# Deeper probability buffering in both attentions with value products grouped by two key tiles, paid for by packed value tiles and shared scratch buffers

A Trainium2 kernel in raw Bass, reviewed for correctness before it was run.

## The reference

~~~python
import numpy as np
import jax
import jax.numpy as jnp
def _softmax(x, axis=-1):
    return jax.nn.softmax(x, axis=axis)
def _gelu(x):
    return jax.nn.gelu(x, approximate=True)
def _silu(x):
    return jax.nn.silu(x)
def _sigmoid(x):
    return jax.nn.sigmoid(x)
def _layernorm(x, axis=-1, eps=1e-05):
    m = jnp.mean(x, axis=axis, keepdims=True)
    v = jnp.var(x, axis=axis, keepdims=True)
    return (x - m) / jnp.sqrt(v + eps)
def _scatter_add(tgt, idx, src, axis=0):
    return tgt.at[idx].add(src)
def _segment_sum(src, seg, n):
    return jax.ops.segment_sum(src, seg, n)
kernel_name = 'mk_conv_attn_hybrid_d2_conv_nhwc384_r4_0fae6f'
def setup_inputs(seed: int=0):
    np.random.seed(seed)
    _w = jnp.asarray
    def _rec_inputs():
        import jax
        import jax.numpy as jnp
        _gk = jax.random.key(seed)
        x = -0.0005963 + 1.001 * jax.random.normal(jax.random.fold_in(_gk, 1), (8, 32, 32, 96), jnp.float32)
        return x
    x = _rec_inputs()
    def _L0_conv_setup():
        import jax, jax.numpy as jnp
        import numpy as np
        B, H, W, C = (8, 32, 32, 96)
        NH, HD = (6, 16)
        SCALE = HD ** (-0.5)
        def _get_rel_pos(rel_pos, q_size, k_size):
            coords = jnp.arange(q_size)[:, None] - jnp.arange(k_size)[None, :] + (k_size - 1)
            return rel_pos[coords]
        key = jax.random.key(seed)
        ks = jax.random.split(key, 7)
        return {'x': jax.random.normal(ks[0], (B, H, W, C), jnp.float32), 'qkv_w': jax.random.normal(ks[1], (C, 3 * C), jnp.float32) * 0.02, 'qkv_b': jax.random.normal(ks[2], (3 * C,), jnp.float32) * 0.02, 'proj_w': jax.random.normal(ks[3], (C, C), jnp.float32) * 0.02, 'proj_b': jax.random.normal(ks[4], (C,), jnp.float32) * 0.02, 'rel_pos_h': jax.random.normal(ks[5], (2 * H - 1, HD), jnp.float32) * 0.02, 'rel_pos_w': jax.random.normal(ks[6], (2 * W - 1, HD), jnp.float32) * 0.02}
    _L0_conv_all = _L0_conv_setup()
    _L0_conv_in = {k: v for k, v in _L0_conv_all.items() if k in ('qkv_w', 'qkv_b', 'proj_w', 'proj_b', 'rel_pos_h', 'rel_pos_w')}
    del _L0_conv_all
    def _L1_attn_setup():
        import jax, jax.numpy as jnp
        import numpy as np
        import math
        B, T, N_EMBD, N_HEAD = (4, 1024, 96, 6)
        HEAD_DIM = N_EMBD // N_HEAD
        key = jax.random.key(seed)
        k1, k2, k3 = jax.random.split(key, 3)
        x = jax.random.normal(k1, (B, T, N_EMBD), dtype=jnp.float32)
        w_attn = jax.random.normal(k2, (N_EMBD, 3 * N_EMBD), dtype=jnp.float32) * 0.02
        w_proj = jax.random.normal(k3, (N_EMBD, N_EMBD), dtype=jnp.float32) * 0.02
        return {'x': x, 'w_attn': w_attn, 'w_proj': w_proj}
    _L1_attn_all = _L1_attn_setup()
    _L1_attn_in = {k: v for k, v in _L1_attn_all.items() if k in ('w_attn', 'w_proj')}
    del _L1_attn_all
    def _L1_ffn_setup():
        import jax, jax.numpy as jnp
        import numpy as np
        NUM_EXPERTS = 4
        TOP_K = 2
        DIM = 96
        HID = 4 * DIM
        key = jax.random.key(seed)
        ks = jax.random.split(key, 5)
        B, S = (16, 512)
        scale_in = 1.0 / np.sqrt(DIM)
        scale_hid = 1.0 / np.sqrt(HID)
        return {'x': jax.random.normal(ks[0], (B, S, DIM), dtype=jnp.float32), 'gate_w': jax.random.normal(ks[1], (DIM, NUM_EXPERTS), dtype=jnp.float32) * scale_in, 'gate_b': jnp.zeros((NUM_EXPERTS,), dtype=jnp.float32), 'w1': jax.random.normal(ks[2], (NUM_EXPERTS, DIM, HID), dtype=jnp.float32) * scale_in, 'b1': jnp.zeros((NUM_EXPERTS, HID), dtype=jnp.float32), 'w2': jax.random.normal(ks[3], (NUM_EXPERTS, HID, DIM), dtype=jnp.float32) * scale_hid, 'b2': jnp.zeros((NUM_EXPERTS, DIM), dtype=jnp.float32)}
    _L1_ffn_all = _L1_ffn_setup()
    _L1_ffn_in = {k: v for k, v in _L1_ffn_all.items() if k in ('gate_w', 'gate_b', 'w1', 'b1', 'w2', 'b2')}
    del _L1_ffn_all
    return {'x': x, 'L0_conv_qkv_w': _L0_conv_in['qkv_w'], 'L0_conv_qkv_b': _L0_conv_in['qkv_b'], 'L0_conv_proj_w': _L0_conv_in['proj_w'], 'L0_conv_proj_b': _L0_conv_in['proj_b'], 'L0_conv_rel_pos_h': _L0_conv_in['rel_pos_h'], 'L0_conv_rel_pos_w': _L0_conv_in['rel_pos_w'], 'L1_attn_w_attn': _L1_attn_in['w_attn'], 'L1_attn_w_proj': _L1_attn_in['w_proj'], 'L1_ffn_gate_w': _L1_ffn_in['gate_w'], 'L1_ffn_gate_b': _L1_ffn_in['gate_b'], 'L1_ffn_w1': _L1_ffn_in['w1'], 'L1_ffn_b1': _L1_ffn_in['b1'], 'L1_ffn_w2': _L1_ffn_in['w2'], 'L1_ffn_b2': _L1_ffn_in['b2']}
def reference(x, L0_conv_qkv_w, L0_conv_qkv_b, L0_conv_proj_w, L0_conv_proj_b, L0_conv_rel_pos_h, L0_conv_rel_pos_w, L1_attn_w_attn, L1_attn_w_proj, L1_ffn_gate_w, L1_ffn_gate_b, L1_ffn_w1, L1_ffn_b1, L1_ffn_w2, L1_ffn_b2):
    import jax
    import jax.numpy as jnp
    def _L0_conv_ref(x, qkv_w, qkv_b, proj_w, proj_b, rel_pos_h, rel_pos_w):
        import jax, jax.numpy as jnp
        import numpy as np
        B, H, W, C = (8, 32, 32, 96)
        NH, HD = (6, 16)
        SCALE = HD ** (-0.5)
        def _get_rel_pos(rel_pos, q_size, k_size):
            coords = jnp.arange(q_size)[:, None] - jnp.arange(k_size)[None, :] + (k_size - 1)
            return rel_pos[coords]
        b, h, w, c = x.shape
        hw = h * w
        qkv = x.reshape(b, hw, c) @ qkv_w + qkv_b
        qkv = qkv.reshape(b, hw, 3, NH, HD).transpose(2, 0, 3, 1, 4)
        qkv = qkv.reshape(3, b * NH, hw, HD)
        q, k, v = (qkv[0], qkv[1], qkv[2])
        attn = jnp.einsum('bqd,bkd->bqk', q * SCALE, k)
        Rh = _get_rel_pos(rel_pos_h, h, h)
        Rw = _get_rel_pos(rel_pos_w, w, w)
        r_q = q.reshape(b * NH, h, w, HD)
        rel_h = jnp.einsum('bhwc,hkc->bhwk', r_q, Rh)
        rel_w = jnp.einsum('bhwc,wkc->bhwk', r_q, Rw)
        attn = attn.reshape(b * NH, h, w, h, w) + rel_h[:, :, :, :, None] + rel_w[:, :, :, None, :]
        attn = attn.reshape(b * NH, hw, hw)
        attn = jax.nn.softmax(attn, axis=-1)
        out = jnp.einsum('bqk,bkd->bqd', attn, v)
        out = out.reshape(b, NH, h, w, HD).transpose(0, 2, 3, 1, 4).reshape(b, h, w, c)
        return out @ proj_w + proj_b
    def _L1_attn_ref(x, w_attn, w_proj):
        import jax, jax.numpy as jnp
        import numpy as np
        import math
        B, T, N_EMBD, N_HEAD = (4, 1024, 96, 6)
        HEAD_DIM = N_EMBD // N_HEAD
        b, t, c = x.shape
        qkv = x @ w_attn
        q, k, v = jnp.split(qkv, 3, axis=-1)
        q = q.reshape(b, t, N_HEAD, HEAD_DIM)
        k = k.reshape(b, t, N_HEAD, HEAD_DIM)
        v = v.reshape(b, t, N_HEAD, HEAD_DIM)
        scale = 1.0 / math.sqrt(HEAD_DIM)
        att = jnp.einsum('bqhd,bkhd->bhqk', q, k) * scale
        causal = jnp.tril(jnp.ones((t, t), dtype=bool))
        att = jnp.where(causal[None, None], att, jnp.finfo(att.dtype).min)
        att = jax.nn.softmax(att, axis=-1)
        out = jnp.einsum('bhqk,bkhd->bqhd', att, v).reshape(b, t, c)
        return out @ w_proj
    def _L1_ffn_ref(x, gate_w, gate_b, w1, b1, w2, b2):
        import jax, jax.numpy as jnp
        import numpy as np
        NUM_EXPERTS = 4
        TOP_K = 2
        DIM = 96
        HID = 4 * DIM
        scores = jnp.einsum('bsd,de->bse', x, gate_w) + gate_b
        probs = jax.nn.softmax(scores, axis=-1)
        topk_vals, topk_idx = jax.lax.top_k(probs, TOP_K)
        mask = jnp.sum(jax.nn.one_hot(topk_idx, NUM_EXPERTS, dtype=probs.dtype), axis=-2)
        masked = probs * mask
        masked = masked / (jnp.sum(masked, axis=-1, keepdims=True) + 1e-09)
        h = jax.nn.gelu(jnp.einsum('bsd,edh->ebsh', x, w1) + b1[:, None, None, :], approximate=False)
        y = jnp.einsum('ebsh,ehd->ebsd', h, w2) + b2[:, None, None, :]
        out = jnp.einsum('bse,ebsd->bsd', masked, y)
        return out
    def _gn(v, G=32, eps=1e-05):
        B_, H_, W_, C_ = v.shape
        g = v.reshape(B_, H_, W_, G, C_ // G)
        m = jnp.mean(g, axis=(1, 2, 4), keepdims=True)
        s = jnp.var(g, axis=(1, 2, 4), keepdims=True)
        return ((g - m) / jnp.sqrt(s + eps)).reshape(v.shape)
    def _ln_c(v, eps=1e-06):
        m = jnp.mean(v, axis=-1, keepdims=True)
        s = jnp.var(v, axis=-1, keepdims=True)
        return (v - m) / jnp.sqrt(s + eps)
    def _ln_t(v, eps=1e-05):
        m = jnp.mean(v, axis=-1, keepdims=True)
        s = jnp.var(v, axis=-1, keepdims=True)
        return (v - m) / jnp.sqrt(s + eps)
    def _to_tokens(v):
        B_, H_, W_, C_ = v.shape
        return v.reshape(B_, H_ * W_, C_)
    def _from_tokens(t, like):
        return t.reshape(like.shape)
    x = x + _L0_conv_ref(_gn(x), L0_conv_qkv_w, L0_conv_qkv_b, L0_conv_proj_w, L0_conv_proj_b, L0_conv_rel_pos_h, L0_conv_rel_pos_w)
    t = _to_tokens(x)
    t = t + _L1_attn_ref(_ln_t(t), L1_attn_w_attn, L1_attn_w_proj)
    t = t + _L1_ffn_ref(_ln_t(t), L1_ffn_gate_w, L1_ffn_gate_b, L1_ffn_w1, L1_ffn_b1, L1_ffn_w2, L1_ffn_b2)
    x = _from_tokens(t, x)
    return x
_drawn_inputs = setup_inputs
def setup_inputs(seed=0):
    import zlib
    import numpy as np
    out = dict(_drawn_inputs(seed))
    spreads = {'L1_ffn_gate_b': (0.0, 0.1), 'L1_ffn_b1': (0.0, 0.1), 'L1_ffn_b2': (0.0, 0.1)}
    factors = {'L0_conv_qkv_w': 6.966,
     'L0_conv_qkv_b': 3.371,
     'L0_conv_proj_w': 5.133,
     'L0_conv_rel_pos_h': 8.0,
     'L0_conv_rel_pos_w': 8.0,
     'L1_attn_w_attn': 4.666,
     'L1_attn_w_proj': 4.416}
    for name, (base, spread) in spreads.items():
        noise = np.random.default_rng([zlib.crc32(name.encode()), seed]).standard_normal(out[name].shape)
        drawn = base * np.exp(spread * noise) if base else spread * noise
        out[name] = jnp.asarray(drawn.astype(out[name].dtype))
    for name, factor in factors.items():
        out[name] = (out[name] * factor).astype(out[name].dtype)
    return out
~~~

## The kernel before

This version passed the check below.

Parts that the change does not touch are left out, as marked.

~~~python
from contextlib import ExitStack
import concourse.bass as bass
from concourse import mybir
F32 = mybir.dt.float32
F32R = mybir.dt.float32r
BF16 = mybir.dt.bfloat16
ALU = mybir.AluOpType
ACT = mybir.ActivationFunctionType
AX = mybir.AxisListType.X
B, HS, WS, C = 8, 32, 32, 96
T = HS * WS
NH, HD = 6, 16
P = 128
NT = T // P
HALF = 512
NC = T // HALF
PAIRS = NH // 2
NE, HID = 4, 384
HJ = HID // P
GROUP = C // 32
SCALE = HD ** -0.5
BIG = 1.0e30
WIN = 2 * HS - 1
GN_EPS, LN_EPS, GATE_EPS = 1e-5, 1e-5, 1e-9
REL_STEP = 4
REL_FILLS = HS // (2 * REL_STEP)
ATT_FILLS = NH * NT
Q_SLOTS = (0, 0, 1, 1, 0, 2)
K_SLOTS = (0, 1, 0, 1, 2, 0)
C_ID, C_GRP, C_TIE, C_S1, C_S2, C_END = 0, 128, 224, 240, 241, 242
STAGES = ("p_gn", "p_qkv0", "gn", "attn1", "p_rel", "lead", "turn", "last_turn", "attn0", "qkv0", "attn0b", "norm", "mix")
LEAD = 6
QKV_AT = 2 * NT + 2
# ... lines 34 to 37 left out
MAX_STEPS = {"attn0": max_steps(0, range(2, NH)), "attn1": max_steps(1, range(2, NH)), "lead": max_steps(0, range(2))}
PER_PAIR = [len(MAX_STEPS[s]) // (PAIRS - 1) for s in ("attn0", "attn1")]
LEAD_EARLY = 8
MAXES = [("max", i) for i in range(2 * NT)]
# ... lines 42 to 45 left out
MIX = seq("gate gates u0 u1 R0 d0 H0 L0 H1 L1 v0 u2 d1 v1 ln den R1 u3 d2 u4 H2 L2 u5 res H3 d3 nrm L3 u6 d4 d5 tr R2 H4 L4 q0 q1 lev V0 "
# ... lines 47 to 67 left out
_ATT = {"attn0": 1, "attn1": 1}
_PROJ = {"norm": 1, "next_mix": 1}
_DEN = {"turn": 1, "next_mix": 1}
_GN = {"p_gn": 1, "gn": 1}
_QKV0 = {"p_qkv0": 1, "qkv0": 1}
_LEVELS = {"p_qkv0": 2, "qkv0": 2, "next_mix": 2}
_NORMS = {**_GN, **_PROJ}
INCS = {
# ... lines 76 to 108 left out
START = 2
# ... lines 110 to 122 left out
PER = {s: total(s, "body") for s in INCS}
# ... lines 124 to 129 left out
    if kind == "second":
        return here
    if kind == "last":
        return here + total(sem, "second") + (B - 3) * PER[sem] + total(sem, "pre")
    return it * PER[sem] + (total(sem, "second") - PER[sem] + here)
def att_t(layer, n):
    return ("attn0b", n - QKV_AT) if layer == 0 and n >= QKV_AT else (f"attn{layer}", n)
def att_m(layer, p):
    return ("attn1", p - 1) if layer else ("attn0", p - 1) if p else ("lead", 0)
def next_layer0(it):
    return kind_of(it) in ("first", "second", "body")
def next_lead(it):
    return kind_of(it) != "last"
def t_slot(stage, n):
    return n % 2
def s_bank(stage, n):
    return n % 2
def q_from(layer, kt):
    return kt * P if layer else 0
def build(nc, x_tok, x_t, consts, hots, masks, w_qkv0, b_qkv0, w_p0, b_p0, rel_h, rel_w, w_qkv1, w_p1, gate_w, gate_b,
          w1, b1, w2, b2, out):
    with ExitStack() as ctx:
        def sb(name, shape, dt=F32):
            return ctx.enter_context(nc.sbuf_tensor(name, shape, dt))
        def ps(name, shape):
            return ctx.enter_context(nc.psum_tensor(name, shape, F32))
        sems = {n: ctx.enter_context(nc.semaphore(n)) for n in INCS}
# ... lines 157 to 200 left out
        const_in = ctx.enter_context(nc.semaphore("const_in"))
        setup = ctx.enter_context(nc.semaphore("setup"))
        first_in = ctx.enter_context(nc.semaphore("first_in"))
        ones_set = ctx.enter_context(nc.semaphore("ones_set"))
        first_x = ctx.enter_context(nc.semaphore("first_x"))
# ... lines 206 to 208 left out
        ident_b = sb("ident_b", [P, P], BF16)
        mask_q = sb("mask_q", [P, P], BF16)
        mask_k = sb("mask_k", [P, P], BF16)
        wqkv = [sb("wqkv0", [C + 1, 3 * C]), sb("wqkv1", [C, 3 * C])]
        wp = [sb("wp0", [C + 1, C]), sb("wp1", [C, C])]
        gw = sb("gw", [C + 1, NE])
        w1s = sb("w1s", [C + 1, NE * HID])
        w2s = sb("w2s", [P, NE * HJ, C])
        b2s = sb("b2s", [C, NE])
        relf = sb("relf", [C, 2, WIN])
        relr = sb("relr", [C, 2, WIN])
        rell = sb("rell", [C, 2, WIN], BF16)
        relt = sb("relt", [C, 2, WIN], BF16)
        x0 = sb("x0", [P, NT, C])
        x1 = sb("x1", [P, NT, C])
        x2 = sb("x2", [P, NT, C])
        xn_tok = sb("xn_tok", [P, NT, C])
        xnt = sb("xnt", [C + 1, T])
        xg = sb("xg", [C + 1, T])
        xf = sb("xf", [C + 1, T])
        split = sb("split", [C, 2, 3, T], BF16)
        resid = sb("resid", [C, T])
        qr = sb("qr", [C + 1, NH, T], BF16)
        kr = sb("kr", [C + 1, NH, T], BF16)
        qa = sb("qa", [P, NH, T], BF16)
        ka = sb("ka", [P, NH, T], BF16)
        qb = sb("qb", [C + 1, NH, T], F32R)
        kb = sb("kb", [C + 1, NH, T], F32R)
        qb_raw, kb_raw = qb[:, :, :].bitcast(F32), kb[:, :, :].bitcast(F32)
        vs = [sb(f"v{l}", [P, NT, NH, 2 * HD]) for l in (0, 1)]
        probs = sb("probs", [P, 4, T])
        wide = qb[0:C, 0:4, :]
        mx = [sb(f"mx{l}", [P, 2, 2 * NT, NC]) for l in (0, 1)]
        mrow = sb("mrow", [P, 2, 2 * NT])
        negm = [sb("negr", [2 * NT, 2, P], F32R), sb("negb", [2 * NT, 2, P], BF16)]
        negm_raw = [negm[0][:, :, :].bitcast(F32), negm[1]]
        ot = sb("ot", [P, PAIRS, HALF])
        au = sb("au", [C, T])
        lb = sb("lb", [C, T])
        il = sb("il", [C, T])
        att = sb("att", [C + 1, T])
        hbuf = probs
        yts = (xg[0:C, :], att[0:C, :])
        res_of = (resid, il)
        gs6 = sb("gs6", [C, 2, 6])
        gsm = sb("gsm", [C, 16])
        gst = sb("gst", [C, 2])
        gm = sb("gm", [C, 8])
        st6 = sb("st6", [P, NT, 6])
        sm = sb("sm", [P, 12, NT])
        g4 = sb("g4", [P, 5, NT, NE])
        g16 = sb("g16", [P, 2, NT, NE, NE])
        gden = sb("gden", [P, 4, NT])
        psT = ps("psT", [P, 2, T])
        psS = ps("psS", [P, 2, HALF])
        psOM = ps("psOM", [P, 2, HALF])
        psO, psM = psOM[:, 0, :], psOM[:, 1, :]
        scr = nc.dram_tensor("scr", [C, 2, 3, T], BF16).ap()
        scr32 = nc.dram_tensor("scr32", [C, 4, T], F32).ap()
        scr_d = scr.rearrange("(h d) s l t -> d s l h t", d=HD)
        scr1 = nc.dram_tensor("scr1", [C, 2, 3, T], BF16).ap()
        scr1_d = scr1.rearrange("(h d) s l t -> d s l h t", d=HD)
        scr32_d = scr32.rearrange("(h d) s t -> d s h t", d=HD)
        loads = [
            (au[0:2 * HS, :], hots), (probs[:, 0, 0:2 * P], masks), (wqkv[1][:, :], w_qkv1),
# ... lines 274 to 283 left out
        def _(sp):
            for sem in sems.values():
                sp.sem_inc(sem, START)
            sp.dma_start(xg[0:C, :], x_t[0]).then_inc(first_x, 16)
# ... lines 288 to 291 left out
            def fill_slots(dst, src_d, s, slots, heads, done):
                for n, l in enumerate(slots):
                    sp.dma_start(dst[n * HD:(n + 1) * HD, heads, :], src_d[:, s, l, heads]).then_inc(done, 16)
            def gather(it, layer, p):
                sp.wait_ge(o_free, upto("o_free", it, f"attn{layer}", p + 1))
                for hh in range(2):
                    for c in range(NC):
                        h, j = 2 * p + hh, 32 * (2 * hh + c)
                        rows, cols = slice(h * HD, (h + 1) * HD), slice(c * HALF, (c + 1) * HALF)
                        sp.dma_start(au[rows, cols], ot[j:j + HD, p, :]).then_inc(au_in, 16)
                        sp.dma_start(lb[rows, cols], ot[j + HD:j + 2 * HD, p, :]).then_inc(au_in, 16)
            def spill_levels(it, st):
                sp.wait_ge(lvl3, upto("lvl3", it, st, 1))
                sp.dma_start(scr[:, 0], split[:, 0]).then_inc(spill_q, 16)
                sp.wait_ge(lvl3, upto("lvl3", it, st, 2))
                sp.dma_start(scr[:, 1], split[:, 1]).then_inc(spill_k, 16)
                sp.wait_ge(spill_q, upto("spill_q", it, st, 16))
                fill_slots(qr, scr_d, 0, Q_SLOTS, slice(0, NH), qr_in)
            def spill_wide(it, st):
                sp.wait_ge(wide3, upto("wide3", it, st, 1))
# ... lines 312 to 316 left out
            def operands0(heads):
                fill_slots(qa, scr_d, 0, Q_SLOTS[:4], heads, ab_in)
                fill_slots(ka, scr_d, 1, K_SLOTS[:4], heads, ab_in)
                for n in range(2):
                    rows = slice(64 + n * HD, 64 + (n + 1) * HD)
                    sp.dma_start(qb_raw[rows, heads, :], scr32_d[:, n, heads]).then_inc(ab_in, 16)
                    sp.dma_start(kb_raw[rows, heads, :], scr32_d[:, 3 - n, heads]).then_inc(ab_in, 16)
            def slots1(it):
                sp.wait_ge(lvl3, upto("lvl3", it, "mix", 1))
                sp.dma_start(scr1[:, 0], split[:, 0]).then_inc(spill_q, 16)
                sp.wait_ge(lvl3_k1, upto("lvl3_k1", it, "mix", 1))
                sp.dma_start(scr1[:, 1], split[:, 1]).then_inc(spill_k, 16)
                sp.wait_ge(spill_q, upto("spill_q", it, "mix", 16))
                sp.wait_ge(rel_full, upto("rel_full", it, "mix", incs("rel_full", "mix", kind_of(it))))
# ... lines 331 to 342 left out
            def attention0(it, row):
                sp.wait_ge(t_free, upto("t_free", it, "attn0", 0))
                sp.dma_start(x0[:, :, :], x_tok[row]).then_inc(x0_in, 16)
                gather(it, 0, 0)
# ... lines 347 to 381 left out
        def _(pe):
            mm = nc.tensor.matmul
            def take_t(it, stage, n):
                pe.wait_ge(t_free, upto("t_free", it, stage, n - 1))
                return psT[:, t_slot(stage, n), :]
            def take_mixed(it, stage, what):
# ... lines 388 to 393 left out
                else:
                    pe.wait_ge(t_free, upto("t_free", it, stage, len(until) - act))
                return psT[:, t_slot(stage, n), :]
            def qk(layer, o, s):
# ... lines 398 to 409 left out
            def bias(it, stage, g):
# ... lines 411 to 422 left out
                if stage == "p_rel":
                    for u in range(2):
                        pe.wait_ge(rel_free, upto("rel_free", it, stage, max(2 * g + u - 1, 0)))
                        for i in range(REL_STEP):
                            products(u, i)
# ... lines 428 to 451 left out
            def attention(it, layer):
                st, v = f"attn{layer}", vs[layer]
                def scores(p, kt, hh, between):
                    h, q0, ks = 2 * p + hh, q_from(layer, kt), slice(kt * P, (kt + 1) * P)
                    ts, n = att_t(layer, (p * NT + kt) * 2 + hh)
# ... lines 457 to 461 left out
                    for c in range(NC):
                        a, b = max(q0, c * HALF), (c + 1) * HALF
                        if a < b:
# ... lines 465 to 467 left out
                            else:
                                last = mm(o[:, a:b], kr[:, h, ks], qr[:, h, a:b], start=True, stop=a != q0)
                                if a == q0:
                                    last = mm(o[:, a:a + P], ident_b[:, :], mask_k[:, :], start=False, stop=True)
                        if c == NC - 1:
                            last.then_inc(t_full, 1)
                        between()
                def values(p, kt):
                    q0 = q_from(layer, kt)
                    if kt == 0:
                        if layer == 1 and p == 0:
                            pe.wait_ge(y_free, upto("y_free", it, st, 0))
                        pe.wait_ge(o_free, upto("o_free", it, st, p))
                    for hh in range(2):
                        ts, n = att_t(layer, (p * NT + kt) * 2 + hh)
                        pe.wait_ge(t_free, upto("t_free", it, ts, n + 1))
                        for c in range(NC):
                            a, j = max(q0, c * HALF), 32 * (2 * hh + c)
                            if a >= (c + 1) * HALF:
                                continue
                            end = NT if layer == 0 else (c + 1) * HALF // P
                            last = mm(psO[j:j + 2 * HD, a - c * HALF:HALF], v[:, kt, 2 * p + hh, :],
                                      probs[:, (2 * kt + hh) % 4, a:(c + 1) * HALF], start=kt == 0, stop=kt == end - 1)
                        last.then_inc(p_used, 1)
                n = PER_PAIR[layer]
                lead = layer == 1 and next_lead(it)
                if layer == 1:
                    pe.wait_ge(l1_in, upto("l1_in", it, "attn1", 0))
                    for fill in range(LEAD):
                        max_scores(it, st, fill)
                for p in range(PAIRS):
                    next_q = layer == 0 and p == 1 and next_layer0(it)
                    skip = LEAD if layer == 1 and p == 0 else 0
                    ahead = [(st, f) for f in range(p * n + skip, (p + 1) * n)] if p + 1 < PAIRS else []
                    if lead and p:
                        early = range(LEAD_EARLY) if p == 1 else range(LEAD_EARLY, len(MAX_STEPS["lead"]))
# ... lines 504 to 511 left out
                            max_scores(it, stage, fill)
                        sent[0] = until
                    if layer == 0:
                        pe.wait_ge(negmax_in, upto("negmax_in", it, st, 16 * p))
                    else:
                        pe.wait_ge(negmax_in, upto("negmax_in", it, st, 16 * p))
                    for kt in range(NT):
                        for hh in range(2):
                            scores(p, kt, hh, between)
                        if kt >= 1:
                            values(p, kt - 1)
                        between()
                        if kt == 0 and next_q:
                            next_qkv(it, "qkv0")
                        if kt == 0 and layer == 1 and p == 1 and next_layer0(it):
                            group_means(it, "gn")
                        if kt == NT - 2 and p + 1 < PAIRS:
                            transpose_max(it, layer, p + 1)
                        elif kt == NT - 2 and lead:
                            transpose_max(it, 0, 0)
                        if layer == 0 and p == PAIRS - 1 and it is not None:
                            if kt == 1:
                                res_norm(it)
                            elif kt == NT - 2:
                                tr_norm(it)
                    values(p, NT - 1)
            def res_norm(it):
                pe.wait_ge(att_ready, upto("att_ready", it, "turn", 1))
                for b in range(NC):
                    pe.wait_ge(s_free, upto("s_free", it, "norm", b - 1))
                    for i in range(4):
                        t = 4 * b + i
                        last = mm(psS[:, b, i * C:(i + 1) * C], att[0:C, t * P:(t + 1) * P], wp[1][:, :], start=True,
                                  stop=True)
                    last.then_inc(s_full, 1)
            def tr_norm(it):
                pe.wait_ge(xn_tok_ready, upto("xn_tok_ready", it, "norm", 1))
                for b in range(NC):
                    pe.wait_ge(s_free, upto("s_free", it, "norm", b + 1))
                    for i in range(4):
                        last = mm(psS[0:C, b, i * P:(i + 1) * P], xn_tok[:, 4 * b + i, :], ident, is_transpose=True,
                                  start=True, stop=True)
                    last.then_inc(s_full, 1)
# ... lines 555 to 660 left out
            def first_rows(it, st):
                fs = fills(st, kind_of(it))
                reduced = len([f for f in fs[:fs.index(("max", 2 * NT - 1)) + 1] if not by_act(f)])
                pe.wait_ge(t_free, upto("t_free", it, st, reduced))
                o = take_mixed(it, st, ("tmax", 0))
                mm(o[0:2 * NT, 0:P], mrow[:, 0, :], ident, is_transpose=True, start=True, stop=True).then_inc(t_full, 1)
            def group_means(it, st):
                pe.wait_ge(gstat, upto("gstat", it, st, 1))
                mm(psM[0:C, 256:258], group, gst[:, :], start=True, stop=True).then_inc(gsum_full, 1)
            def next_qkv(it, st):
                pe.wait_ge(xnt_gn, upto("xnt_gn", it, "gn" if st == "qkv0" else "p_gn", 1))
# ... lines 672 to 721 left out
        def _(act):
            A = nc.scalar.activation
            def rstd_guess(it, stage, v, lnv, y):
                act.wait_ge(var_ready, upto("var_ready", it, stage, 1))
                A(lnv, v, ACT.Ln).then_inc(ln_var, 1)
                act.wait_ge(ln_var, upto("ln_var", it, stage, 1))
                A(y, lnv, ACT.Exp, scale=-0.5).then_inc(rs0, 1)
            def exp_table():
                nc.scalar.preload_act_table_set("natural_log_exp_and_others")
            def levels_a(it, stage, layer, s):
                n = s if layer == 0 else fills(stage, kind_of(it)).index(("qk", s))
                if s == 0:
                    act.wait_ge(spill_q, upto("spill_q", it, stage, 0))
                    act.wait_ge(spill_k, upto("spill_k", it, stage, 0))
                act.wait_ge(t_full, upto("t_full", it, stage, n + 1))
                A(split[:, s, 0, :], psT[0:C, t_slot(stage, n), :], ACT.Copy, scale=(1.0, SCALE)[s]).then_inc(lvl1, 1)
            def keep_values(it, stage, layer, b):
                n = 2 + b if stage == "p_qkv0" else fills(stage, kind_of(it)).index(("val" if layer else "val0", b))
                act.wait_ge(t_full, upto("t_full", it, stage, n + 1))
                A(vs[layer][:, 4 * b:4 * b + 4, :, 0:HD],
                  psT[:, t_slot(stage, n), 0:4 * C].rearrange("p (t h d) -> p t h d", t=4, h=NH),
                  ACT.Copy).then_inc(ta_free, 1)
            def levels_b(it, stage, layer, s):
                if stage == "qkv0":
                    act.wait_ge(r_free, upto("r_free", it, stage, s + 1))
                else:
                    freed = s + 1
                    if layer == 1:
                        fs = fills(stage, kind_of(it))
                        freed = len([f for f in fs[:fs.index(("qk", s)) + 1] if not by_act(f)])
                    act.wait_ge(t_free, upto("t_free", it, stage, freed))
                A(split[:, s, 1, :], res_of[s][0:C, :], ACT.Copy).then_inc(lvl2, 1)
            def levels_c(it, stage, s):
                act.wait_ge(lvl1, upto("lvl1", it, stage, s + 1))
                A(wide[:, 2 * s, :], split[:, s, 0, :], ACT.Copy)
                act.wait_ge(lvl3, upto("lvl3", it, stage, s + 1))
                A(wide[:, 2 * s + 1, :], split[:, s, 2, :], ACT.Copy).then_inc(wide3, 1)
            def neg_max(it, layer, p):
                ms, n = att_m(layer, p)
                act.wait_ge(m_full, upto("m_full", it, ms, n + 1))
                act.wait_ge(negmax_in, upto("negmax_in", it, ms, 16 * max(p - 2, 0) if layer else 0))
                A(negm[layer][:, p % 2, :], psM[0:2 * NT, 0:P], ACT.Copy, scale=-1.0).then_inc(m_free, 1)
                act.wait_ge(m_free, upto("m_free", it, ms, n + 1))
                row = (qb_raw, qr)[layer][C:C + 1, 2 * p:2 * p + 2, :]
                act.dma_start(row.rearrange("o h (t q) -> o (h t) q", q=P),
                              negm_raw[layer][:, p % 2, :]).then_inc(negmax_in, 16)
            def first_negated(it, st):
# ... lines 769 to 771 left out
                act.wait_ge(negmax_in, upto("negmax_in", it, st, 0))
                A(negm[1][:, 0, :], psT[0:2 * NT, t_slot(st, fill), 0:P], ACT.Copy, scale=-1.0).then_inc(ta_free, 1)
                act.wait_ge(ta_free, upto("ta_free", it, st, len([f for f in fs[:fill + 1] if by_act(f)])))
                act.dma_start(qr[C:C + 1, 0:2, :].rearrange("o h (t q) -> o (h t) q", q=P),
                              negm[1][:, 0, :]).then_inc(negmax_in, 16)
            def attention(it, layer):
                st = f"attn{layer}"
                def evacuate(p):
                    if layer == 0 and p == 0 and it is not None:
                        act.wait_ge(att_ready, upto("att_ready", it, "attn0", 0))
                    act.wait_ge(p_used, upto("p_used", it, st, 2 * NT * (p + 1)))
                    act.wait_ge(au_in, upto("au_in", it, st, 0))
                    A(ot[:, p, :], psO, ACT.Copy).then_inc(o_free, 1)
                if layer == 1:
                    exp_table()
                for p in range(PAIRS):
                    next_q = layer == 0 and next_layer0(it)
                    for kt in range(NT):
                        for hh in range(2):
                            n = (p * NT + kt) * 2 + hh
                            ts, m = att_t(layer, n)
                            act.wait_ge(t_full, upto("t_full", it, ts, m + 1))
                            act.wait_ge(p_used, upto("p_used", it, st, max(n - 3, 0)))
                            q0 = q_from(layer, kt)
                            A(probs[:, n % 4, q0:T], psT[:, t_slot(ts, m), q0:T], ACT.Exp).then_inc(t_free, 1)
                        if kt == 0 and p >= 1:
                            evacuate(p - 1)
                        if next_q and p == 1 and kt == 0:
                            for s in range(2):
                                levels_a(it, "qkv0", 0, s)
                        if kt == NT - 2 and p + 1 < PAIRS:
                            neg_max(it, layer, p + 1)
                        elif kt == NT - 2 and layer == 1 and next_lead(it):
                            neg_max(it, 0, 0)
                        if kt == 2 and p == 1 and layer == 1 and next_layer0(it):
                            rstd_guess(it, "gn", gm[:, 3:4], gm[:, 4:5], gm[:, 5:6])
                        if kt == 2 and p == 0 and layer == 0 and it is not None:
                            den(it, "turn")
                        if layer == 0 and p == PAIRS - 1 and it is not None and kt == 2:
                            rstd_guess(it, "norm", sm[:, 5, :], sm[:, 6, :], sm[:, 7, :])
                        if next_q and p == 1 and kt in (1, 2):
# ... lines 813 to 818 left out
            def den(it, stage):
                act.wait_ge(au_in, upto("au_in", it, stage, 0))
                act.wait_ge(lvl3, upto("lvl3", it, stage, 0))
                A(il[:, :], lb[:, :], ACT.Ln).then_inc(lnl, 1)
                act.wait_ge(lnl, upto("lnl", it, stage, 1))
                A(il[:, :], il[:, :], ACT.Exp, scale=-1.0).then_inc(il0, 1)
            def rel_high(it, stage, k):
                g, u = divmod(k, 2)
# ... lines 827 to 830 left out
                rows, cols = rel_views(qa, 64, g, u)
                A(rows[0], rows[1], ACT.Copy).then_inc(rel_lead, 1)
                A(cols[0], cols[1], ACT.Copy).then_inc(rel_lead, 1)
            def tr(it, stage, layer):
                n = fills(stage, kind_of(it)).index(("tr", layer))
                act.wait_ge(t_full, upto("t_full", it, stage, n + 1))
                A(xnt[0:C, :], psT[0:C, t_slot(stage, n), :], ACT.Copy).then_inc(ta_free, 1)
            def gelu(it, stage, n):
                fill = fills(stage, kind_of(it)).index(("up", n))
# ... lines 840 to 845 left out
                act.wait_ge(t_full, upto("t_full", it, stage, fill + 1))
                A(hbuf[:, n % 4, :], psT[:, t_slot(stage, fill), :], ACT.Gelu).then_inc(ta_free, 1)
            def expert_out(it, stage, x):
                i = x
                act.wait_ge(y_full, upto("y_full", it, stage, max(i - 1, 0)))
                for c in range(NC):
                    act.wait_ge(s_full, upto("s_full", it, stage, 2 * i + c + 1))
                    A(yts[x % 2][:, c * HALF:(c + 1) * HALF], psS[0:C, c, :], ACT.Identity,
                      bias=b2s[:, x:x + 1]).then_inc(s_free, 1)
            def mix(it):
                for what, n in steps("mix", kind_of(it)):
                    if what == "gate":
                        act.wait_ge(gate_max_ready, upto("gate_max_ready", it, "mix", 1))
                        A(g4[:, 1], g4[:, 0], ACT.Exp).then_inc(gate_exp_ready, 1)
                    elif what == "val0":
                        keep_values(it, "mix", 0, n)
# ... lines 862 to 913 left out
            attention(B - 1, 1)
            den(B - 1, "turn")
            rstd_guess(B - 1, "norm", sm[:, 5, :], sm[:, 6, :], sm[:, 7, :])
            mix(B - 1)
        @block.gpsimd
        def _(pool):
            def level3(it, stage):
                for s in range(1 if stage == "mix" else 2):
                    pool.wait_ge(lvl2, upto("lvl2", it, stage, s + 1))
                    nc.gpsimd.tensor_tensor(split[:, s, 2, :], res_of[s][0:C, :], split[:, s, 1, :],
                                            ALU.subtract).then_inc(lvl3, 1)
            def den(it):
                g = nc.gpsimd
                pool.wait_ge(il0, upto("il0", it, "turn", 1))
                g.tensor_tensor(lb[:, :], lb[:, :], il[:, :], ALU.mult).then_inc(pool_chain, 1)
                pool.wait_ge(pool_chain, upto("pool_chain", it, "turn", 1))
                g.tensor_tensor(lb[:, :], lb[:, :], il[:, :], ALU.mult).then_inc(pool_chain, 1)
                g.tensor_tensor(att[0:C, :], il[:, :], il[:, :], ALU.add).then_inc(pool_chain, 1)
                pool.wait_ge(pool_chain, upto("pool_chain", it, "turn", 3))
                g.tensor_tensor(il[:, :], att[0:C, :], lb[:, :], ALU.subtract).then_inc(pool_chain, 1)
                pool.wait_ge(pool_chain, upto("pool_chain", it, "turn", 4))
                g.tensor_tensor(att[0:C, :], il[:, :], au[:, :], ALU.mult).then_inc(att_ready, 1)
            for ones in (xg[C:C + 1, :], xnt[C:C + 1, :], xf[C:C + 1, :], att[C:C + 1, :], kr[C:C + 1, :, :],
                         kb[C:C + 1, :, :].bitcast(F32)):
                nc.gpsimd.memset(ones, 1.0).then_inc(ones_set, 1)
            level3(None, "p_qkv0")
            level3(None, "qkv0")
# ... lines 941 to 951 left out
        def _(dve):
            V = nc.vector
            done = [0]
            def ready(ins):
                done[0] += 1
                ins.then_inc(setup, 1)
                dve.wait_ge(setup, done[0])
            def constants():
                dve.wait_ge(const_in, 16 * len(loads))
                dve.wait_ge(first_in, 16 * len(first_loads))
                hot = au[0:2 * HS, :]
                ready(V.tensor_copy(rell[:, :, :], relf[:, :, :]))
                ready(V.scalar_tensor_tensor(out=relr[:, :, :], in0=rell[:, :, :], scalar=cst[0:C, C_S1:C_S1 + 1],
                                             in1=relf[:, :, :], op0=ALU.mult, op1=ALU.add))
                ready(V.tensor_copy(rell[:, :, :], relr[:, :, :]))
                ready(V.scalar_tensor_tensor(out=relt[:, :, :], in0=rell[:, :, :], scalar=cst[0:C, C_S2:C_S2 + 1],
                                             in1=relr[:, :, :], op0=ALU.mult, op1=ALU.add))
                for h in range(NH):
                    ready(V.tensor_copy(ka[64:128, h, :], hot))
                    ready(V.tensor_copy(kb[0:64, h, :], hot))
                ready(V.tensor_copy(ident_b[:, :], ident))
                ready(V.tensor_copy(mask_q[:, :], probs[:, 0, 0:P]))
                ready(V.tensor_copy(mask_k[:, :], probs[:, 0, P:2 * P]))
                for ones in (vs[0][:, :, :, HD:2 * HD], vs[1][:, :, :, HD:2 * HD]):
                    ready(V.memset(ones, 1.0))
                ready(V.memset(mx[0][:, :, :, :], -BIG))
                ready(V.memset(mx[1][:, :, :, :], -BIG))
                while done[0] < n_setup:
                    ready(V.memset(gden[:, 3, :], 1.0))
                assert done[0] == n_setup, done[0]
            count = {}
            def link(it, stage, ins):
                key = (it, stage)
                count[key] = count.get(key, 0) + 1
# ... lines 986 to 1016 left out
            def group_norm(it, st):
                newton(it, st, gm[:, 3:4], gm[:, 5:6], gm[:, 6:7], gm[:, 7:8])
                V.tensor_scalar(xg[0:C, :], xg[0:C, :], gm[:, 0:1], gm[:, 7:8], ALU.subtract,
                                ALU.mult).then_inc(xnt_gn, 1)
            def residual(it, stage, layer, s):
                n = s if layer == 0 else fills(stage, kind_of(it)).index(("qk", s))
                dve.wait_ge(lvl1, upto("lvl1", it, stage, s + 1))
                if layer == 0 and s == 1:
                    dve.wait_ge(att_ready, upto("att_ready", it, stage, 0))
                V.scalar_tensor_tensor(out=res_of[s][0:C, :], in0=psT[0:C, t_slot(stage, n), :],
                                       scalar=(1.0, SCALE)[s], in1=split[:, s, 0, :], op0=ALU.mult,
                                       op1=ALU.subtract).then_inc(r_free if stage == "qkv0" else t_free, 1)
            def maxima(it, st, fills):
                layer = 1 if st == "attn1" else 0
                for fill in fills:
                    h, t, kc = MAX_STEPS[st][fill]
                    dve.wait_ge(s_full, upto("s_full", it, st, fill + 1))
                    p = h // 2
                    V.reduce_max(mx[layer][:, p % 2, (h % 2) * NT + t, kc:kc + 1],
                                 psS[:, s_bank(st, fill), 0:max_cols(layer, t, kc)], AX).then_inc(s_free, 1)
                    if (fill + 1) % PER_PAIR[layer] == 0:
                        dve.wait_ge(s_free, upto("s_free", it, st, fill + 1))
                        dve.wait_ge(m_full, upto("m_full", it, st, max(p - 1 - layer, 0)))
                        V.tensor_tensor(mrow[:, p % 2, :], mx[layer][:, p % 2, :, 0], mx[layer][:, p % 2, :, 1],
                                        ALU.max).then_inc(rowmax, 1)
            def den(it, st):
                dve.wait_ge(il0, upto("il0", it, "turn" if st == "last_turn" else st, 1))
                link(it, st, V.tensor_tensor(lb[:, :], lb[:, :], il[:, :], ALU.mult))
                link(it, st, V.scalar_tensor_tensor(out=il[:, :], in0=lb[:, :], scalar=2.0, in1=il[:, :],
                                                op0=ALU.subtract, op1=ALU.mult))
                V.scalar_tensor_tensor(out=att[0:C, :], in0=il[:, :], scalar=-1.0, in1=au[:, :], op0=ALU.mult,
                                       op1=ALU.mult).then_inc(att_ready, 1)
            def res(it, st, layer):
                old, new = ((x0, x1), (x1, x2))[layer]
                new_b, old_b = (x[:, :, :].rearrange("p (b t) c -> p b (t c)", b=NC) for x in (new, old))
                if layer == 0:
# ... lines 1053 to 1055 left out
                    o = psT[:, t_slot(st, n), :].rearrange("p (b r) -> p b r", b=NC)[:, :, 0:4 * C]
                    V.tensor_tensor(new_b, o, old_b, ALU.add).then_inc(t_free, 1)
                    freed = len([f for f in fills(st, kind_of(it))[:n + 1] if not by_act(f)])
                    dve.wait_ge(t_free, upto("t_free", it, st, freed))
                else:
                    dve.wait_ge(out_done, upto("out_done", it, st, 0))
# ... lines 1062 to 1116 left out
            def first_maxima(it, st, n):
# ... lines 1118 to 1121 left out
                dve.wait_ge(t_full, upto("t_full", it, st, fill + 1))
                V.reduce_max(mrow[:, 0, n:n + 1], psT[:, t_slot(st, fill), 0:cols], AX).then_inc(t_free, 1)
            def expert_add(it, stage, x):
                i = x
# ... lines 1126 to 1132 left out
            def norm(it):
                res(it, "norm", 1)
                nrm(it, "norm", 1)
                for b in range(NC):
                    dve.wait_ge(s_full, upto("s_full", it, "norm", 2 + b + 1))
                    V.tensor_copy(xf[0:C, b * HALF:(b + 1) * HALF], psS[0:C, b, :]).then_inc(s_free, 1)
            def rel_low(it, stage, k):
                g, u = divmod(k, 2)
# ... lines 1141 to 1145 left out
            def mix(it):
                st = "mix"
                for what, n in steps(st, kind_of(it)):
# ... lines 1149 to 1158 left out
                        den(it, st)
                    elif what == "res":
                        res(it, st, n)
                    elif what == "nrm":
                        nrm(it, st, n)
                    elif what == "qk":
                        residual(it, st, 1, n)
                    elif what == "lev":
                        dve.wait_ge(lvl2, upto("lvl2", it, st, 2))
                        V.tensor_tensor(split[:, 1, 2, :], res_of[1][0:C, :], split[:, 1, 1, :],
                                        ALU.subtract).then_inc(lvl3_k1, 1)
                    elif what == "max":
                        first_maxima(it, st, n)
            def attention1(it):
                per = PER_PAIR[1]
                maxima(it, "attn1", range(per))
                if next_layer0(it):
                    group_stats(it, "gn")
                    maxima(it, "attn1", range(per, per + 6))
# ... lines 1178 to 1247 left out
def kernel(x, L0_conv_qkv_w, L0_conv_qkv_b, L0_conv_proj_w, L0_conv_proj_b, L0_conv_rel_pos_h, L0_conv_rel_pos_w,
# ... lines 1249 to 1252 left out
    def table(r):
        return np.tile(np.asarray(r)[::-1].T, (len(K_SLOTS), 1))
# ... lines 1255 to 1269 left out
    args = [nc.dram_tensor(n, a.shape, mybir.dt.from_np(a.dtype), kind="ExternalInput").ap()
            for n, a in arrays.items()]
    out = nc.dram_tensor("out", (B, P, NT, C), F32, kind="ExternalOutput").ap()
# ... lines 1273 to 1277 left out
~~~

## The change

The change gives the attention loops six probability slots instead of four. TensorE can then issue the value products of two key tiles together after the scores of a third, with ScalarE running further ahead. The SBUF comes from three places: two heads share one block of ones as `[V0 | ones | V1]`, the relative-position setup tables move into `lb`, and `resid` is dropped. Layer 0's first residual now lives in `xnt` and layer 1's in `au`, each at a time when that buffer is idle.

~~~diff
--- before.py
+++ after.py
@@ -135,8 +135,9 @@
 def att_t(layer, n):
     return ("attn0b", n - QKV_AT) if layer == 0 and n >= QKV_AT else (f"attn{layer}", n)
 def att_m(layer, p):
     return ("attn1", p - 1) if layer else ("attn0", p - 1) if p else ("lead", 0)
+P_BUFS = 6
 def next_layer0(it):
     return kind_of(it) in ("first", "second", "body")
 def next_lead(it):
     return kind_of(it) != "last"
@@ -214,11 +215,8 @@
         gw = sb("gw", [C + 1, NE])
         w1s = sb("w1s", [C + 1, NE * HID])
         w2s = sb("w2s", [P, NE * HJ, C])
         b2s = sb("b2s", [C, NE])
-        relf = sb("relf", [C, 2, WIN])
-        relr = sb("relr", [C, 2, WIN])
-        rell = sb("rell", [C, 2, WIN], BF16)
         relt = sb("relt", [C, 2, WIN], BF16)
         x0 = sb("x0", [P, NT, C])
         x1 = sb("x1", [P, NT, C])
         x2 = sb("x2", [P, NT, C])
@@ -226,18 +224,17 @@
         xnt = sb("xnt", [C + 1, T])
         xg = sb("xg", [C + 1, T])
         xf = sb("xf", [C + 1, T])
         split = sb("split", [C, 2, 3, T], BF16)
-        resid = sb("resid", [C, T])
         qr = sb("qr", [C + 1, NH, T], BF16)
         kr = sb("kr", [C + 1, NH, T], BF16)
         qa = sb("qa", [P, NH, T], BF16)
         ka = sb("ka", [P, NH, T], BF16)
         qb = sb("qb", [C + 1, NH, T], F32R)
         kb = sb("kb", [C + 1, NH, T], F32R)
         qb_raw, kb_raw = qb[:, :, :].bitcast(F32), kb[:, :, :].bitcast(F32)
-        vs = [sb(f"v{l}", [P, NT, NH, 2 * HD]) for l in (0, 1)]
-        probs = sb("probs", [P, 4, T])
+        vs = [sb(f"v{l}", [P, NT, PAIRS, 3 * HD]) for l in (0, 1)]
+        probs = sb("probs", [P, P_BUFS, T])
         wide = qb[0:C, 0:4, :]
         mx = [sb(f"mx{l}", [P, 2, 2 * NT, NC]) for l in (0, 1)]
         mrow = sb("mrow", [P, 2, 2 * NT])
         negm = [sb("negr", [2 * NT, 2, P], F32R), sb("negb", [2 * NT, 2, P], BF16)]
@@ -245,12 +242,14 @@
         ot = sb("ot", [P, PAIRS, HALF])
         au = sb("au", [C, T])
         lb = sb("lb", [C, T])
         il = sb("il", [C, T])
+        relf, relr = (lb[:, n * 2 * WIN:(n + 1) * 2 * WIN].rearrange("p (a w) -> p a w", a=2) for n in (0, 1))
+        rell = lb[:, 4 * WIN:5 * WIN].bitcast(BF16).rearrange("p (a w) -> p a w", a=2)
         att = sb("att", [C + 1, T])
         hbuf = probs
         yts = (xg[0:C, :], att[0:C, :])
-        res_of = (resid, il)
+        res_of = ((xnt, il), (au, il))
         gs6 = sb("gs6", [C, 2, 6])
         gsm = sb("gsm", [C, 16])
         gst = sb("gst", [C, 2])
         gm = sb("gm", [C, 8])
@@ -297,10 +296,11 @@
                 for hh in range(2):
                     for c in range(NC):
                         h, j = 2 * p + hh, 32 * (2 * hh + c)
                         rows, cols = slice(h * HD, (h + 1) * HD), slice(c * HALF, (c + 1) * HALF)
-                        sp.dma_start(au[rows, cols], ot[j:j + HD, p, :]).then_inc(au_in, 16)
-                        sp.dma_start(lb[rows, cols], ot[j + HD:j + 2 * HD, p, :]).then_inc(au_in, 16)
+                        a, b = (j + HD, j) if hh else (j, j + HD)
+                        sp.dma_start(au[rows, cols], ot[a:a + HD, p, :]).then_inc(au_in, 16)
+                        sp.dma_start(lb[rows, cols], ot[b:b + HD, p, :]).then_inc(au_in, 16)
             def spill_levels(it, st):
                 sp.wait_ge(lvl3, upto("lvl3", it, st, 1))
                 sp.dma_start(scr[:, 0], split[:, 0]).then_inc(spill_q, 16)
                 sp.wait_ge(lvl3, upto("lvl3", it, st, 2))
@@ -485,10 +485,10 @@
                             a, j = max(q0, c * HALF), 32 * (2 * hh + c)
                             if a >= (c + 1) * HALF:
                                 continue
                             end = NT if layer == 0 else (c + 1) * HALF // P
-                            last = mm(psO[j:j + 2 * HD, a - c * HALF:HALF], v[:, kt, 2 * p + hh, :],
-                                      probs[:, (2 * kt + hh) % 4, a:(c + 1) * HALF], start=kt == 0, stop=kt == end - 1)
+                            last = mm(psO[j:j + 2 * HD, a - c * HALF:HALF], v[:, kt, p, hh * HD:(hh + 2) * HD],
+                                      probs[:, (2 * kt + hh) % P_BUFS, a:(c + 1) * HALF], start=kt == 0, stop=kt == end - 1)
                         last.then_inc(p_used, 1)
                 n = PER_PAIR[layer]
                 lead = layer == 1 and next_lead(it)
                 if layer == 1:
@@ -517,9 +517,10 @@
                         pe.wait_ge(negmax_in, upto("negmax_in", it, st, 16 * p))
                     for kt in range(NT):
                         for hh in range(2):
                             scores(p, kt, hh, between)
-                        if kt >= 1:
+                        if kt >= 2 and kt % 2 == 0:
+                            values(p, kt - 2)
                             values(p, kt - 1)
                         between()
                         if kt == 0 and next_q:
                             next_qkv(it, "qkv0")
@@ -533,8 +534,9 @@
                             if kt == 1:
                                 res_norm(it)
                             elif kt == NT - 2:
                                 tr_norm(it)
+                    values(p, NT - 2)
                     values(p, NT - 1)
             def res_norm(it):
                 pe.wait_ge(att_ready, upto("att_ready", it, "turn", 1))
                 for b in range(NC):
@@ -737,10 +739,10 @@
                 A(split[:, s, 0, :], psT[0:C, t_slot(stage, n), :], ACT.Copy, scale=(1.0, SCALE)[s]).then_inc(lvl1, 1)
             def keep_values(it, stage, layer, b):
                 n = 2 + b if stage == "p_qkv0" else fills(stage, kind_of(it)).index(("val" if layer else "val0", b))
                 act.wait_ge(t_full, upto("t_full", it, stage, n + 1))
-                A(vs[layer][:, 4 * b:4 * b + 4, :, 0:HD],
-                  psT[:, t_slot(stage, n), 0:4 * C].rearrange("p (t h d) -> p t h d", t=4, h=NH),
+                pairs = vs[layer][:, 4 * b:4 * b + 4].rearrange("p t g (s d) -> p (t g) s d", d=HD)
+                A(pairs[:, :, 0:3:2], psT[:, t_slot(stage, n), 0:4 * C].rearrange("p (g s d) -> p g s d", s=2, d=HD),
                   ACT.Copy).then_inc(ta_free, 1)
             def levels_b(it, stage, layer, s):
                 if stage == "qkv0":
                     act.wait_ge(r_free, upto("r_free", it, stage, s + 1))
@@ -749,9 +751,9 @@
                     if layer == 1:
                         fs = fills(stage, kind_of(it))
                         freed = len([f for f in fs[:fs.index(("qk", s)) + 1] if not by_act(f)])
                     act.wait_ge(t_free, upto("t_free", it, stage, freed))
-                A(split[:, s, 1, :], res_of[s][0:C, :], ACT.Copy).then_inc(lvl2, 1)
+                A(split[:, s, 1, :], res_of[layer][s][0:C, :], ACT.Copy).then_inc(lvl2, 1)
             def levels_c(it, stage, s):
                 act.wait_ge(lvl1, upto("lvl1", it, stage, s + 1))
                 A(wide[:, 2 * s, :], split[:, s, 0, :], ACT.Copy)
                 act.wait_ge(lvl3, upto("lvl3", it, stage, s + 1))
@@ -790,11 +792,11 @@
                         for hh in range(2):
                             n = (p * NT + kt) * 2 + hh
                             ts, m = att_t(layer, n)
                             act.wait_ge(t_full, upto("t_full", it, ts, m + 1))
-                            act.wait_ge(p_used, upto("p_used", it, st, max(n - 3, 0)))
+                            act.wait_ge(p_used, upto("p_used", it, st, max(n + 1 - P_BUFS, 0)))
                             q0 = q_from(layer, kt)
-                            A(probs[:, n % 4, q0:T], psT[:, t_slot(ts, m), q0:T], ACT.Exp).then_inc(t_free, 1)
+                            A(probs[:, n % P_BUFS, q0:T], psT[:, t_slot(ts, m), q0:T], ACT.Exp).then_inc(t_free, 1)
                         if kt == 0 and p >= 1:
                             evacuate(p - 1)
                         if next_q and p == 1 and kt == 0:
                             for s in range(2):
@@ -919,9 +921,9 @@
         def _(pool):
             def level3(it, stage):
                 for s in range(1 if stage == "mix" else 2):
                     pool.wait_ge(lvl2, upto("lvl2", it, stage, s + 1))
-                    nc.gpsimd.tensor_tensor(split[:, s, 2, :], res_of[s][0:C, :], split[:, s, 1, :],
+                    nc.gpsimd.tensor_tensor(split[:, s, 2, :], res_of[stage == "mix"][s][0:C, :], split[:, s, 1, :],
                                             ALU.subtract).then_inc(lvl3, 1)
             def den(it):
                 g = nc.gpsimd
                 pool.wait_ge(il0, upto("il0", it, "turn", 1))
@@ -971,10 +973,10 @@
                     ready(V.tensor_copy(kb[0:64, h, :], hot))
                 ready(V.tensor_copy(ident_b[:, :], ident))
                 ready(V.tensor_copy(mask_q[:, :], probs[:, 0, 0:P]))
                 ready(V.tensor_copy(mask_k[:, :], probs[:, 0, P:2 * P]))
-                for ones in (vs[0][:, :, :, HD:2 * HD], vs[1][:, :, :, HD:2 * HD]):
-                    ready(V.memset(ones, 1.0))
+                for v in vs:
+                    ready(V.memset(v[:, :, :, HD:2 * HD], 1.0))
                 ready(V.memset(mx[0][:, :, :, :], -BIG))
                 ready(V.memset(mx[1][:, :, :, :], -BIG))
                 while done[0] < n_setup:
                     ready(V.memset(gden[:, 3, :], 1.0))
@@ -1022,9 +1024,9 @@
                 n = s if layer == 0 else fills(stage, kind_of(it)).index(("qk", s))
                 dve.wait_ge(lvl1, upto("lvl1", it, stage, s + 1))
                 if layer == 0 and s == 1:
                     dve.wait_ge(att_ready, upto("att_ready", it, stage, 0))
-                V.scalar_tensor_tensor(out=res_of[s][0:C, :], in0=psT[0:C, t_slot(stage, n), :],
+                V.scalar_tensor_tensor(out=res_of[layer][s][0:C, :], in0=psT[0:C, t_slot(stage, n), :],
                                        scalar=(1.0, SCALE)[s], in1=split[:, s, 0, :], op0=ALU.mult,
                                        op1=ALU.subtract).then_inc(r_free if stage == "qkv0" else t_free, 1)
             def maxima(it, st, fills):
                 layer = 1 if st == "attn1" else 0
@@ -1164,9 +1166,9 @@
                     elif what == "qk":
                         residual(it, st, 1, n)
                     elif what == "lev":
                         dve.wait_ge(lvl2, upto("lvl2", it, st, 2))
-                        V.tensor_tensor(split[:, 1, 2, :], res_of[1][0:C, :], split[:, 1, 1, :],
+                        V.tensor_tensor(split[:, 1, 2, :], res_of[1][1][0:C, :], split[:, 1, 1, :],
                                         ALU.subtract).then_inc(lvl3_k1, 1)
                     elif what == "max":
                         first_maxima(it, st, n)
             def attention1(it):
~~~

## The check

The check is the build for the chip, then a run in the instruction-level simulator with its race detector on. The run must end, and the outputs must be finite and agree with the reference within bounds. The ways it can end:

A. it passes
B. a data race: two accesses to the same memory (SBUF, PSUM or DRAM) that nothing orders, a PSUM bank conflict among them
C. a semaphore race: a wait that different increments can meet, or an increment or clear that is not ordered with a wait and can change what the wait sees
D. deadlock or hang: instructions wait on each other for ever, whether the build finds the cycle, the simulator stops, or the run times out
E. NaN or inf turns up in an output or on the way
F. wrong values: finite, but they differ from the reference by more than the check allows
G. a read of memory that was never written or still holds another tile's data, or an access out of bounds
H. the build refuses the kernel: no space, an operand or instruction that the hardware rules do not allow, or a check of the builder such as low-precision accumulation
I. the chip stops the program with an error

## The review, before the run

**SBUF space.** Per partition, `probs` grows by 2·1024·4 = 8192 bytes. The savings are 3072 (`vs`), 4096 (`resid`) and 1260 (`relf`, `relr`, `rell`), 8428 in total. It fits.

**Packed values.** Head 0 takes columns 0:32 (`[V0 | ones]`) and head 1 takes 16:48 (`[ones | V1]`). `gather` swaps its source rows with `a, b = (j + HD, j) if hh else (j, j + HD)`, which agrees. In `keep_values`, destination and source are both [128, 12, 2, 16] in (tile, pair) order. The setup increments stay at two memsets. Safe.

**`lb` as setup scratch.** The tables are read only in `constants()`. `lb` is first overwritten by a `gather`, at the same point as `au`, which already held `hots`. Safe. The narrowing bitcast gives 126 bf16 columns, which divides by two.

**`xnt` as layer 0 residual.** Layer 1's products read `xnt` in mix, well before `qkv0` writes it. ScalarE's `tr` rewrites it only after `den` has waited for `lvl3` up to the start of mix, so Pool's read is finished. Safe.

**`au` as layer 1 residual.** VectorE's own `den` has already read `au`. The next writer is the layer 1 gather on SP, after `slots1` waited for mix's `lvl3`. Safe.

**Deadlock.** Score n needs exp n-2, and that exp needs `p_used` ≥ n-7. At an even kt the last score has n = 2kt+1, so it needs 2kt-6 value steps, and 2kt-4 are done. At an odd kt even more are done. Each pair ends with tiles 6 and 7, so 16 increments per pair remain and `evacuate` is met. No cycle.

**Slot reuse on ScalarE.** Exp n overwrites exp n-6, and `max(n + 1 - P_BUFS, 0)` waits for n-5 completed value steps. That is right if TensorE reads step n from slot n % 6.

**Slot index on TensorE: the least trusted place.** ScalarE writes `probs[:, n % P_BUFS, q0:T]` with `n = (p * NT + kt) * 2 + hh`. TensorE reads `probs[:, (2 * kt + hh) % P_BUFS, ...]`, without p. A pair advances n by 16. With four slots 16 % 4 = 0, so the two expressions agreed. With six, 16 % 6 = 4 and 32 % 6 = 2, so they agree only for p = 0.

Trace the prologue's layer 0, p = 1:

- Exps 16 to 21 go to slots 4, 5, 0, 1, 2, 3.
- After the scores of kt = 2 (n = 20, 21), two-slot `psT` reuse has made TensorE wait for exps 18 and 19 only.
- `values(1, 0)` reads slots 0 and 1. These hold exps 18 and 19 instead of 16 and 17: ordered, but the wrong key tile.
- `values(1, 1)` waits for `t_free` of exps 18 and 19, then reads slots 2 and 3.
- Those slots are the targets of exps 20 and 21. Exp 20 waits only for its `t_full` and `p_used` ≥ 15, already met by pair 0's 16.

So ScalarE's write of slot 2 and TensorE's read of it have no order either way. The Trainium skill's architecture overview says engines run in parallel and are ordered only through semaphores; no wait here connects the two. Pair 2 repeats it with offset 2: `values(2, 0)` reads slot 0, where exp 36 is landing.

Every slot was written during pair 0, so this is not an uninitialised read. The stale probabilities are finite, so NaN is unlikely. Without a race detector the outputs would be wrong for heads 2 to 5, since probabilities meet the wrong V tile. The detector should stop the run earlier, in the first layer 0 attention.

**Other users of `probs`.** `hbuf[:, n % 4, :]` uses slots 0 to 3, separated from attention by TensorE order and `t_full`. Safe.

Chances: A 2%, B 82%, C 1%, D 2%, E 1%, F 7%, G 1%, H 4%, I 0%.

Forecast: B.

## The result

The version failed with a data race.

~~~text
RaceCondition: Single-core race (core 0)
READ(probs) without proper synchronization with prior op WRITE(probs) which is Activation instruction #59, but this READ is only synchronized with Activation instructions through #57.
Prior Instruction I-12213 : ACT Activation wait:S[p_used]>=17 out=[dt.float32@probs_set+2048:[[6144, 128], [1, 1024]]] in=[dt.float32@psT_set:[[2048, 128], [1, 1024]], 0, 1, 0] func=ActivationFunctionType.Exp  update:S[t_free]++1
Current Instruction I-1611 :  PE Matmult wait:S[t_free]>=23 out=[dt.float32@psOM_set:[[1024, 32], [1, 512]]] in=[dt.float32@probs_set+2048:[[6144, 128], [1, 512]], dt.float32@v0_set+192:[[1152, 128], [1, 32]]] start_tensor_calc=False stop_tensor_calc=False tile_size=(128, 32) tile_position=(0, 0) 
~~~

## The repair

A later version passed the same check. Against the failing version:

~~~diff
--- before.py
+++ after.py
@@ -481,19 +481,19 @@
                     for hh in range(2):
                         ts, n = att_t(layer, (p * NT + kt) * 2 + hh)
                         pe.wait_ge(t_free, upto("t_free", it, ts, n + 1))
                         for c in range(NC):
                             a, j = max(q0, c * HALF), 32 * (2 * hh + c)
                             if a >= (c + 1) * HALF:
                                 continue
                             end = NT if layer == 0 else (c + 1) * HALF // P
                             last = mm(psO[j:j + 2 * HD, a - c * HALF:HALF], v[:, kt, p, hh * HD:(hh + 2) * HD],
-                                      probs[:, (2 * kt + hh) % P_BUFS, a:(c + 1) * HALF], start=kt == 0, stop=kt == end - 1)
+                                      probs[:, ((p * NT + kt) * 2 + hh) % P_BUFS, a:(c + 1) * HALF], start=kt == 0, stop=kt == end - 1)
                         last.then_inc(p_used, 1)
                 n = PER_PAIR[layer]
                 lead = layer == 1 and next_lead(it)
                 if layer == 1:
                     pe.wait_ge(l1_in, upto("l1_in", it, "attn1", 0))
                     for fill in range(LEAD):
                         max_scores(it, st, fill)
                 for p in range(PAIRS):
                     next_q = layer == 0 and p == 1 and next_layer0(it)
~~~

## Why

The change gives `probs` six slots. ScalarE writes slot `n % P_BUFS`, with `n = (p * NT + kt) * 2 + hh` running over all three pairs. TensorE still reads `probs[:, (2 * kt + hh) % P_BUFS, a:(c + 1) * HALF]`, which leaves out `p`.

One pair advances n by 2·8 = 16. With four slots 16 % 4 = 0, so the short index named the same slot. With six slots 16 % 6 = 4 and 32 % 6 = 2, so writer and reader agree only in pair 0.

**Decoding the message.**

- `probs_set+2048` with a row of 6144 elements is slot 2, since each slot has 1024.
- The matmul's `v0_set+192` lies in a value tile of 144 elements per key tile and 48 per pair: 144 + 48 = 192. That is kt = 1, p = 1, hh = 0, so the reader is `values(1, 1)` in layer 0. Its step is n = (8 + 1)·2 = 18, and its operand is in slot 18 % 6 = 0. It reads slot (2·1 + 0) % 6 = 2.
- The write waits for `p_used` at 17. With `START = 2` that is 15 completed value steps, so n + 1 - 6 = 15 and n = 20. Exp 20 goes to slot 2.

**Order of events.** At p = 1, kt = 2, TensorE issues scores 20 and 21 and then `values(1, 0)` and `values(1, 1)`. Exp 20 needs its own `t_full` and 15 value steps, and pair 0 already gave 16. It may therefore run while TensorE is in these products.

TensorE's wait for step 18 covers exps up to 18, and taking the `psT` slot for score 21 covers exps up to 19. Nothing covers exp 20.

This also shows why slot 2 is reported rather than slot 0. `values(1, 0)` reads slots 0 and 1, which by then hold exps 18 and 19. Those are ordered before the read, but they belong to the wrong key tile.

**The repair.** One line changes, to `probs[:, ((p * NT + kt) * 2 + hh) % P_BUFS, a:(c + 1) * HALF]`. Step n then reads the slot that exp n wrote. The existing wait, `upto("t_free", it, ts, n + 1)`, orders exp n before the read. The existing `max(n + 1 - P_BUFS, 0)` on `p_used` orders the read before exp n + 6 overwrites the slot.

Both waits were already correct for the full index, and the repair adds none. It cures the fault, because the products also get their proper operands again.

**Not involved.** The packed `vs`, the swapped rows in `gather`, the set-up tables in `lb`, the new `res_of`, and the grouping of two `values` calls all stay in the passing version. The grouping fixes where in the trip the reads fall, but is not itself at fault.

**Not settled.** The tool's #59 is the write decoded above as exp 20. Its #57 cannot be tied to an exp, because the ScalarE work of lines 813 to 818 is left out. The constant in `t_free>=23` is consistent with `START`, two earlier increments and 19, but the `INCS` table is left out. How far the outputs would have been off is not run.

## On a chip

Yes: by the code, `values(1, 0)` multiplies exps 18 and 19 with the value tile of steps 16 and 17 whatever the timing, so heads after the first pair come out wrong. On top of that, `values(1, 1)` can read a slot that ScalarE is filling, which the Trainium skill's "The Big Picture" page calls a real hazard when no semaphore orders the engines. This was not run on a chip.

## The review in hindsight

The review named the cause and the letter. The deciding step was to write the two slot expressions side by side and reduce a pair's advance modulo both depths: "With four slots 16 % 4 = 0, so the two expressions agreed. With six, 16 % 6 = 4 and 32 % 6 = 2".

It then did not stop at "wrong slot", which alone would have pointed to F. It counted what TensorE had waited for when it reached each product. That showed `values(1, 0)` reading ordered but wrong data, and `values(1, 1)` reading slot 2 against exp 20. The report names exactly this pair: slot 2, a `p_used` target of 15 steps, and a value offset that decodes to p = 1, kt = 1.

Its checks of the reserve (slot reuse by `p_used`, space, shared scratch, packed values) are consistent with the repaired version, which keeps all of those parts and passes.

## What to carry to other kernels

When the depth of a ring of buffers changes, find every expression that indexes it and check that writer and reader reduce the same running count. A reader that drops an outer loop's term which the writer keeps is right only while that loop's advance is a multiple of the depth, as 16 is of 4 and not of 6. Then compare the slot each wait protects with the slot actually addressed: here both waits counted steps correctly and still left the access unordered.
